# Attention-output loads in the routing stage: from a three-tile ring to whole-batch double buffering

A Trainium2 kernel in raw Bass, reviewed for correctness before it was run.

## The reference

~~~python
import numpy as np
import jax
import jax.numpy as jnp
def _softmax(x, axis=-1):
    return jax.nn.softmax(x, axis=axis)
def _gelu(x):
    return jax.nn.gelu(x, approximate=True)
def _silu(x):
    return jax.nn.silu(x)
def _sigmoid(x):
    return jax.nn.sigmoid(x)
def _layernorm(x, axis=-1, eps=1e-05):
    m = jnp.mean(x, axis=axis, keepdims=True)
    v = jnp.var(x, axis=axis, keepdims=True)
    return (x - m) / jnp.sqrt(v + eps)
def _scatter_add(tgt, idx, src, axis=0):
    return tgt.at[idx].add(src)
def _segment_sum(src, seg, n):
    return jax.ops.segment_sum(src, seg, n)
kernel_name = 'mk_early_fusion_d1_tok_img1024_r4_a8685e'
def setup_inputs(seed: int=0):
    np.random.seed(seed)
    _w = jnp.asarray
    def _rec_inputs():
        import jax
        import jax.numpy as jnp
        _rk = jax.random.key(seed)
        x = -0.00150118 + 0.499729 * jax.random.normal(jax.random.fold_in(_rk, 1), (8, 256, 64, 2), jnp.float32)
        txt = 0.00326275 + 2.8086 * jax.random.normal(jax.random.fold_in(_rk, 2), (8, 512, 256), jnp.float32)
        return (x, txt)
    x, txt = _rec_inputs()
    def _L0_tok_setup():
        import jax, jax.numpy as jnp
        import numpy as np
        import math
        H = 256
        N = 64
        CH = 1
        SEQ_L = 256
        key = jax.random.key(seed)
        k1, k2, k3, k4 = jax.random.split(key, 4)
        log_dt = jax.random.uniform(k1, (H,), dtype=jnp.float32, minval=math.log(0.001), maxval=math.log(0.1))
        inv_A_real = jnp.log(0.5 * jnp.ones((H, N), jnp.float32)) + 0.1 * jax.random.normal(k2, (H, N), dtype=jnp.float32)
        A_imag = jnp.broadcast_to(math.pi * jnp.arange(N, dtype=jnp.float32), (H, N)).copy()
        B_ri = jax.random.normal(k3, (H, N, 2), dtype=jnp.float32) * 0.5
        C_ri = jax.random.normal(k4, (CH, H, N, 2), dtype=jnp.float32) * 0.5
        return {'log_dt': log_dt, 'inv_A_real': inv_A_real, 'A_imag': A_imag, 'B_ri': B_ri, 'C_ri': C_ri, 'L': SEQ_L}
    _L0_tok_all = _L0_tok_setup()
    _L0_tok_in = {k: v for k, v in _L0_tok_all.items() if k in ('log_dt', 'inv_A_real', 'A_imag', 'B_ri')}
    del _L0_tok_all
    def _L0_attn_setup():
        import jax, jax.numpy as jnp
        import numpy as np
        H, KV, DH = (16, 4, 64)
        def _rotate_half(t):
            t1, t2 = (t[..., :DH // 2], t[..., DH // 2:])
            return jnp.concatenate([-t2, t1], axis=-1)
        key = jax.random.key(seed)
        k1, k2, k3, k4, k5 = jax.random.split(key, 5)
        B, L, D = (1, 1024, 256)
        s = 0.02
        return {'x': jax.random.normal(k1, (B, L, D), dtype=jnp.float32), 'Wq': jax.random.normal(k2, (D, H * DH), dtype=jnp.float32) * s, 'Wk': jax.random.normal(k3, (D, KV * DH), dtype=jnp.float32) * s, 'Wv': jax.random.normal(k4, (D, KV * DH), dtype=jnp.float32) * s, 'Wo': jax.random.normal(k5, (H * DH, D), dtype=jnp.float32) * s}
    _L0_attn_all = _L0_attn_setup()
    _L0_attn_in = {k: v for k, v in _L0_attn_all.items() if k in ('Wq', 'Wk', 'Wv', 'Wo')}
    del _L0_attn_all
    def _L0_ffn_setup():
        import jax, jax.numpy as jnp
        import numpy as np
        HIDDEN = 256
        NUM_EXPERTS = 8
        TOP_K = 2
        B, S = (4, 256)
        key = jax.random.key(seed)
        ks = jax.random.split(key, 8)
        H, E = (HIDDEN, NUM_EXPERTS)
        sc = lambda fan_in: 1.0 / np.sqrt(fan_in)
        x = jax.random.normal(ks[0], (B, S, H), dtype=jnp.float32)
        Wr = jax.random.uniform(ks[1], (H, E), minval=-sc(H), maxval=sc(H), dtype=jnp.float32)
        br = jax.random.uniform(ks[2], (E,), minval=-sc(H), maxval=sc(H), dtype=jnp.float32)
        W1 = jax.random.uniform(ks[3], (E, H, 2 * H), minval=-sc(H), maxval=sc(H), dtype=jnp.float32)
        b1 = jax.random.uniform(ks[4], (E, 2 * H), minval=-sc(H), maxval=sc(H), dtype=jnp.float32)
        W2 = jax.random.uniform(ks[5], (E, 2 * H, H), minval=-sc(2 * H), maxval=sc(2 * H), dtype=jnp.float32)
        b2 = jax.random.uniform(ks[6], (E, H), minval=-sc(2 * H), maxval=sc(2 * H), dtype=jnp.float32)
        return {'x': x, 'Wr': Wr, 'br': br, 'W1': W1, 'b1': b1, 'W2': W2, 'b2': b2}
    _L0_ffn_all = _L0_ffn_setup()
    _L0_ffn_in = {k: v for k, v in _L0_ffn_all.items() if k in ('Wr', 'br', 'W1', 'b1', 'W2', 'b2')}
    del _L0_ffn_all
    return {'x': x, 'txt': txt, 'L0_tok_log_dt': _L0_tok_in['log_dt'], 'L0_tok_inv_A_real': _L0_tok_in['inv_A_real'], 'L0_tok_A_imag': _L0_tok_in['A_imag'], 'L0_tok_B_ri': _L0_tok_in['B_ri'], 'L0_attn_Wq': _L0_attn_in['Wq'], 'L0_attn_Wk': _L0_attn_in['Wk'], 'L0_attn_Wv': _L0_attn_in['Wv'], 'L0_attn_Wo': _L0_attn_in['Wo'], 'L0_ffn_Wr': _L0_ffn_in['Wr'], 'L0_ffn_br': _L0_ffn_in['br'], 'L0_ffn_W1': _L0_ffn_in['W1'], 'L0_ffn_b1': _L0_ffn_in['b1'], 'L0_ffn_W2': _L0_ffn_in['W2'], 'L0_ffn_b2': _L0_ffn_in['b2']}
def reference(x, txt, L0_tok_log_dt, L0_tok_inv_A_real, L0_tok_A_imag, L0_tok_B_ri, L0_attn_Wq, L0_attn_Wk, L0_attn_Wv, L0_attn_Wo, L0_ffn_Wr, L0_ffn_br, L0_ffn_W1, L0_ffn_b1, L0_ffn_W2, L0_ffn_b2):
    import jax
    import jax.numpy as jnp
    def _L0_tok_ref(log_dt, inv_A_real, A_imag, B_ri, C_ri, L):
        import jax, jax.numpy as jnp
        import numpy as np
        import math
        H = 256
        N = 64
        CH = 1
        SEQ_L = 256
        dt = jnp.exp(log_dt)
        A = -jnp.exp(inv_A_real) + 1j * A_imag
        B = B_ri[..., 0] + 1j * B_ri[..., 1]
        C = C_ri[..., 0] + 1j * C_ri[..., 1]
        dtA = A * dt[:, None]
        dA = (1.0 + dtA / 2) / (1.0 - dtA / 2)
        C_term = C * B[None]
        log_dA = jnp.log(dA)
        V = jnp.exp(log_dA[:, :, None] * jnp.arange(L))
        K = 2.0 * jnp.einsum('chn,hnl->chl', C_term, V).real
        return K.astype(jnp.float32)
    def _L0_attn_ref(x, Wq, Wk, Wv, Wo):
        import jax, jax.numpy as jnp
        import numpy as np
        H, KV, DH = (16, 4, 64)
        def _rotate_half(t):
            t1, t2 = (t[..., :DH // 2], t[..., DH // 2:])
            return jnp.concatenate([-t2, t1], axis=-1)
        B, L, D = x.shape
        G = H // KV
        q = (x @ Wq).reshape(B, L, H, DH)
        k = (x @ Wk).reshape(B, L, KV, DH)
        v = (x @ Wv).reshape(B, L, KV, DH)
        inv_freq = 1.0 / 10000.0 ** (jnp.arange(0, DH, 2, dtype=jnp.float32) / DH)
        t = jnp.arange(L, dtype=jnp.float32)
        freqs = t[:, None] * inv_freq[None, :]
        emb = jnp.concatenate([freqs, freqs], axis=-1)[None, :, None, :]
        cos, sin = (jnp.cos(emb), jnp.sin(emb))
        q = q * cos + _rotate_half(q) * sin
        k = k * cos + _rotate_half(k) * sin
        qg = q.reshape(B, L, KV, G, DH)
        scale = DH ** (-0.5)
        attn = jnp.einsum('bqkgd,bskd->bkgqs', qg, k) * scale
        attn = jax.nn.softmax(attn, axis=-1)
        out = jnp.einsum('bkgqs,bskd->bqkgd', attn, v).reshape(B, L, H * DH)
        return out @ Wo
    def _L0_ffn_ref(x, Wr, br, W1, b1, W2, b2):
        import jax, jax.numpy as jnp
        import numpy as np
        HIDDEN = 256
        NUM_EXPERTS = 8
        TOP_K = 2
        B, S = (4, 256)
        B_, S_, H = x.shape
        xf = x.reshape(-1, H)
        logits = xf @ Wr + br
        topk_w, topk_idx = jax.lax.top_k(logits, TOP_K)
        topk_w = jax.nn.softmax(topk_w, axis=-1)
        gate = jnp.sum(jax.nn.one_hot(topk_idx, NUM_EXPERTS, dtype=xf.dtype) * topk_w[..., None], axis=1)
        h = jax.nn.relu(jnp.einsum('th,ehf->etf', xf, W1) + b1[:, None, :])
        y = jnp.einsum('etf,efh->eth', h, W2) + b2[:, None, :]
        out = jnp.einsum('te,eth->th', gate, y)
        return out.reshape(B_, S_, H)
    h = _L0_tok_ref(L0_tok_log_dt, L0_tok_inv_A_real, L0_tok_A_imag, L0_tok_B_ri, x, 256)
    h = jnp.concatenate([h, txt], axis=1)
    h = h + _L0_attn_ref(_layernorm(h, axis=-1), L0_attn_Wq, L0_attn_Wk, L0_attn_Wv, L0_attn_Wo)
    h = h + _L0_ffn_ref(_layernorm(h, axis=-1), L0_ffn_Wr, L0_ffn_br, L0_ffn_W1, L0_ffn_b1, L0_ffn_W2, L0_ffn_b2)
    return h
_drawn_inputs = setup_inputs
def setup_inputs(seed=0):
    import zlib
    import numpy as np
    out = dict(_drawn_inputs(seed))
    spreads = {}
    factors = {'L0_tok_inv_A_real': 2.679,
     'L0_attn_Wq': 8.0,
     'L0_attn_Wk': 8.0,
     'L0_attn_Wv': 8.0,
     'L0_attn_Wo': 8.0,
     'L0_ffn_br': 27.488,
     'L0_ffn_b1': 58.103,
     'L0_ffn_b2': 30.701,
     'L0_ffn_Wr': 2.799,
     'L0_ffn_W1': 3.988,
     'L0_ffn_W2': 3.003}
    for name, (base, spread) in spreads.items():
        noise = np.random.default_rng([zlib.crc32(name.encode()), seed]).standard_normal(out[name].shape)
        drawn = base * np.exp(spread * noise) if base else spread * noise
        out[name] = jnp.asarray(drawn.astype(out[name].dtype))
    for name, factor in factors.items():
        out[name] = (out[name] * factor).astype(out[name].dtype)
    return out
~~~

## The kernel before

This version passed the check below.

Parts that the change does not touch are left out, as marked.

~~~python
import math
from contextlib import ExitStack
import numpy as np
import concourse.bass as bass
from concourse import mybir
P = 128
NB, SEQ, D = 8, 768, 256
IMG, TXT = 256, 512
NS = 64
HEADS, KV, DH = 16, 4, 64
GH = HEADS // KV
TT = SEQ // P
IT = IMG // P
KC = D // P
TOK = NB * SEQ
NE, FF, TOPK = 8, 512, 2
FC = FF // P
EPS = 1e-5
LOADED = (5 * KC + 2) * 16
NIT = NB * KV
STRIDE = TOK + P
SLOTS = NE * STRIDE
NT = TOK * TOPK // P + NE
DX = D + 8
# ... lines 25 to 28 left out
ALU = mybir.AluOpType
ACT = mybir.ActivationFunctionType
AX = mybir.AxisListType
# ... lines 32 to 43 left out
def vandermonde(nc, sem, io, ident, img_d, acc2_d, wq, wk, wv, wr, br, loaded):
    AN, BN = 4, 64
    GM = NB * AN
    HH = IMG // P
    SL = 16
    SQUARE = [8, 16, 32]
    LOG2E, MAGIC = 1.4426950408889634, 12582912.0
    LN2HI, LN2LO = 0.693359375, -2.12194440e-4
    with ExitStack() as ctx:
        def sb(name, shape, dt=F32):
            return ctx.enter_context(nc.sbuf_tensor(name, shape, dt))
# ... lines 55 to 74 left out
        ps = ctx.enter_context(nc.psum_tensor("ps_v", [P, 8, 512], F32))
# ... lines 76 to 79 left out
        stored = sem("v_stored")
        zero = sb("v_zero", [P, SEQ // P * D])
        zero_ready, zeroed = sem("v_zero_ready"), sem("v_zeroed")
        id_ready, known, sq_ready = sem("v_id_ready"), sem("v_known"), sem("v_sq_ready")
        with nc.Block() as block:
            @block.sync
            def _(sp):
# ... lines 87 to 92 left out
                for c in range(KC):
                    rows = slice(P * c, P * c + P)
                    sp.dma_start(wv[:, c], io["Wv"][rows]).then_inc(loaded, 16)
                    for h in range(2):
                        half = slice(DH // 2 * h, DH // 2 * (h + 1))
                        for w, name in ((wk, "Wk"), (wq, "Wq")):
                            sp.dma_start(w[:, c, h].rearrange("p (x d) -> p x d", d=DH // 2),
                                         io[name][rows].rearrange("p (x d) -> p x d", d=DH)[:, :, half]).then_inc(loaded, 16)
                sp.dma_start(wr[:], io["Wr"].rearrange("(k p) n -> p k n", p=P)).then_inc(loaded, 16)
                sp.dma_start(br[:], io["br"].unsqueeze(0).to_broadcast([P, NE])).then_inc(loaded, 16)
# ... lines 103 to 112 left out
            def _(pool):
# ... lines 114 to 120 left out
                for b in range(NB):
                    pool.dma_start(acc2_d[SEQ * b:SEQ * b + SEQ, :].rearrange("(p t) d -> p (t d)", p=P), zero[:]).then_inc(zeroed, 16)
                pool.wait_ge(zeroed, 16 * NB)
            @block.scalar
            def _(act):
                act.wait_ge(loaded_a, 64)
                act.activation(nat[0][:], inva[:].rearrange("p a n -> p (a n)"), ACT.Exp).then_inc(exp_done, 1)
                for stage, k in enumerate(SQUARE):
                    act.wait_ge(known, stage + 1)
                    b = slice(k // 2 + 1, k + 1)
                    act.activation(square(0, k // 2), wre[:, :, b], ACT.Square)
                    act.activation(square(1, k // 2), wim[:, :, b], ACT.Square).then_inc(sq_ready, 1)
# ... lines 133 to 168 left out
            def _(v):
# ... lines 170 to 186 left out
                for hh in range(HH):
                    cols = slice(hh * NS, hh * NS + NS)
                    v.tensor_scalar(a[:, cols], e[:, cols], dt[:, hh:hh + 1], -0.5, ALU.mult, ALU.mult)
                    link(v.tensor_scalar(w[:, cols], aim[:, hh, :], dt[:, hh:hh + 1], 0.5, ALU.mult, ALU.mult))
# ... lines 191 to 224 left out
                for stage, k in enumerate(SQUARE):
                    v.nop().then_inc(known, 1)
                    odd, even = slice(k + 1, 2 * k, 2), slice(k + 2, 2 * k + 1, 2)
                    a, b = slice(k // 2, k), slice(k // 2 + 1, k + 1)
                    mark(v.scalar_tensor_tensor(out=wim[:, :, even], in0=wre[:, :, b], scalar=2.0, in1=wim[:, :, b], op0=ALU.mult, op1=ALU.mult))
                    cmul(wre[:, :, odd], wim[:, :, odd], wre[:, :, a], wim[:, :, a], wre[:, :, b], wim[:, :, b])
# ... lines 231 to 239 left out
                for q in range(4):
                    heads = slice(P // 4 * q, P // 4 * (q + 1))
                    shape = [P, P // 4, AN, NB]
                    t1, t2, t3, t4 = (tm[k][:, 0:AN * NB * P // 4].rearrange("p (h a c) -> p h a c", a=AN, c=NB) for k in range(4))
# ... lines 244 to 252 left out
def attention(nc, sem, io, ident, img_d, oT_d, wq, wk, wv, loaded):
    STEPS = GH * TT
    HALF = SEQ // 2
    QD = 32
    NQ, NJ = P // QD, SEQ // QD
    HALFSTEPS = STEPS // 2
    RING = 4
    HH = DH // 2
    TURN = [(0, 0), (0, 1), (1, 0), (1, 1)]
    Q_JOBS = [("q", c, h) for c, h in TURN]
    K_JOBS = [("k", c, h) for c, h in TURN]
    N_JOBS = [("n", n, 0) for n in range(3)]
    V_JOBS = [("v", n, 0) for n in range(TT // 2)]
    JOBS = [Q_JOBS, Q_JOBS + N_JOBS, Q_JOBS + K_JOBS, Q_JOBS + V_JOBS]
    FIRST = N_JOBS + K_JOBS + Q_JOBS + V_JOBS + Q_JOBS
    FIRST_AT = {"n": 0, "k": 3, "q": 7, "v": 11, "q1": 14}
    PER_BATCH = sum(len(u) for u in JOBS)
    JOB_AT = {0: [], 4: [17, 21, 23, 23], 7: [17, 19, 19, 21, 21, 23, 23], 8: [17, 17, 19, 19, 21, 21, 23, 23]}
    GROUP = 3
    GROUP_AT = {2 * n + 1: n for n in range(NJ // GROUP)}
    TURN_AT = {s: [s - 3, s - 2] for s in range(3, STEPS, 2)}
    TURN_AT[STEPS - 1] += [STEPS - 2, STEPS - 1]
    O_AT = {16: (0, 1), 17: (2, 3)}
    INV_AT = 17
    STATS_AT = [(KV - 2, 17), (KV - 2, 19), (KV - 2, 21), (KV - 1, 17), (KV - 1, 19), (KV - 1, 21)]
    STATS_1_AT = [(0, 17), (0, 17), (0, 19), (0, 19), (0, 21), (0, 21)]
    LINKS = 6
    NORMS = 2 * TT + 15
    Q_MOVES, K_MOVES, V_MOVES = 4 * GH, 4, NQ * NQ
    with ExitStack() as ctx:
        def sb(name, shape, dt=F32):
            return ctx.enter_context(nc.sbuf_tensor(name, shape, dt))
        table = sb("a_table", [P, 2, SEQ])
        x, st, mv = sb("a_x", [P, TT, D]), sb("a_st", [P, TT, 6]), sb("a_mv", [P, TT, 2])
        ve, y, y2 = sb("a_ve", [P, TT]), sb("a_y", [P, TT]), sb("a_y2", [P, TT])
        xT = sb("a_xT", [P, KC, SEQ])
        raw = sb("a_raw", [P, 4, 2, HALF])
        prod = sb("a_prod", [P, 4, HALF])
        qp, kp = sb("a_qp", [P, 2, SEQ]), sb("a_kp", [P, 2, SEQ])
        qT = sb("a_qT", [P, 2, GH, SEQ])
        kT = sb("a_kT", [P, 2, HALF])
        vraw, vrep = sb("a_vraw", [P, KV, TT, DH]), sb("a_vrep", [P, NQ, TT, DH])
        nmax, rsum = sb("a_nmax", [P, RING]), sb("a_rsum", [P, 2, STEPS])
        inv, invT = sb("a_inv", [P, QD]), sb("a_invT", [P, QD])
        invrow = sb("a_invrow", [P, 2, TT, NQ, QD])
        prob = sb("a_prob", [P, RING, SEQ])
        probT = sb("a_probT", [P, NJ, STEPS, QD])
        o = sb("a_o", [P, 2, TT, NQ, QD])
        inv_d = nc.dram_tensor("inv_d", (QD, NQ, QD), F32, kind="Internal").ap()
        S = ctx.enter_context(nc.psum_tensor("ps_s", [P, 2, 2, 512], F32))
        O = ctx.enter_context(nc.psum_tensor("ps_o", [P, NQ, 512], F32))
# ... lines 304 to 347 left out
        def keys(par, c, j, rows):
            half = slice(HALFSTEPS * c, HALFSTEPS * c + HALFSTEPS)
            return probT[rows, half, j, :] if par else probT[rows, j, half, :]
        def rotate(eng, job, c, number, scratch, made, free):
            done, base = part[job], number * LINKS
            tok = slice(HALF * c, HALF * c + HALF)
            slot = 2 * (job == "k") + c
            lower, upper, cos, sin = raw[:, slot, 0, :], raw[:, slot, 1, :], table[:, 0, tok], table[:, 1, tok]
            out = qp if job == "q" else kp
            eng.wait_ge(x_out, made)
# ... lines 358 to 360 left out
            if free:
                eng.wait_ge(*free)
            eng.tensor_tensor(out[:, 0, tok], scratch[0], scratch[1], ALU.subtract).then_inc(done, 1)
            eng.tensor_tensor(out[:, 1, tok], scratch[2], scratch[3], ALU.add).then_inc(done, 1)
            eng.wait_ge(done, base + LINKS)
        with nc.Block() as block:
            @block.sync
            def _(sp):
                def load(b):
                    sp.dma_start(x[:, 0:IT, :], img_d[b].rearrange("(t p) d -> p t d", p=P)).then_inc(x_in, 16)
                    sp.dma_start(x[:, IT:TT, :], io["txt"][b].rearrange("(t p) d -> p t d", p=P)).then_inc(x_in, 16)
# ... lines 372 to 401 left out
                def iteration(b, g):
                    i = b * KV + g
                    if first_it(i):
                        hold(sp, x_done, len(N_JOBS))
                        load(1)
                    if g == KV - 2 and b + 2 < NB:
                        hold(sp, x_done, job_no(b, 1, len(JOBS[1])))
                        load(b + 2)
                    if not last_it(i):
                        pause(sp, scores_ready, i * STEPS)
# ... lines 412 to 422 left out
                def drain():
                    move_inv(NIT - 1)
                    store(NIT - 1)
                    hold(sp, o_stored, NIT * 16)
                load(0)
                sp.dma_start(table[:], io["rotary"]).then_inc(table_in, 16)
                hold(sp, part["k"], 2 * LINKS)
# ... lines 430 to 433 left out
            def _(pe):
                def project(X, job, c, h, xn, g):
                    if job == "n":
                        for m in range(4):
                            k, t = (4 * c + m) // TT, (4 * c + m) % TT
                            last = pe.transpose(X[:, P * m:P * m + P], x[:, t, P * k:P * k + P], ident[:])
                    elif job == "v":
                        for t in range(2):
                            tok = slice(P * (2 * c + t), P * (2 * c + t) + P)
                            for k in range(KC):
                                last = pe.matmul(X[:, KV * DH * t:KV * DH * (t + 1)], xn[:, k, tok], wv[:, k, :], start=(k == 0), stop=(k == KC - 1))
                    else:
                        for k in range(KC):
# ... lines 447 to 449 left out
                def scores(b, g, s):
# ... lines 451 to 456 left out
                    for r in range(2):
                        rows = slice(DH * r, DH * r + DH)
                        last = pe.matmul(S[:, s % 2, r, 0:HALF], qT[rows, par, 2 * hp + c, P * t:P * t + P], kT[rows, par, :], start=True, stop=True)
                    last.then_inc(scores_ready, 1)
                def values(par, j):
                    for c in range(2):
                        for q in range(NQ):
                            rows = slice(QD * q, QD * q + QD)
                            last = pe.matmul(O[DH * c:DH * c + DH, q, 0:HALF], vrep[rows, j % NQ, j // NQ, :], keys(par, c, j, rows),
                                             start=(j == 0), stop=(j == NJ - 1))
# ... lines 467 to 475 left out
                def iteration(b, g):
                    i = b * KV + g
                    for s in range(STEPS):
# ... lines 479 to 481 left out
                        for n, (job, c, h) in jobs_at(b, g, s):
# ... lines 483 to 485 left out
                            if (job, c) == ("n", 0):
                                pe.wait_ge(norm_ready, b + 2)
                            project(O[:, n % NQ], job, c, h, xT, (g + 2) % KV)
                def drain():
                    for n in range(NJ // GROUP):
# ... lines 491 to 493 left out
                for n, (job, c, h) in enumerate(FIRST):
                    wait(pe, x_out, len(N_JOBS) if n == len(N_JOBS) else n - NQ + 1)
                    project(O[:, n % NQ], job, c, h, xT, 0 if n < FIRST_AT["q1"] else 1)
                pe.wait_ge(x_out, FIRST_AT["q1"])
                loop(pe, iteration, drain)
# ... lines 499 to 592 left out
                    link = k.link
                    def refine():
                        link(v.tensor_tensor(y2[:], y[:], y[:], ALU.mult))
                        link(v.tensor_tensor(y2[:], y2[:], ve[:], ALU.mult))
                        link(v.tensor_scalar(y2[:], y2[:], -0.5, 1.5, ALU.mult, ALU.add))
                        link(v.tensor_tensor(y[:], y[:], y2[:], ALU.mult))
                    if at == 0:
                        v.wait_ge(x_in, n * 32 + 32)
                        if n:
                            v.wait_ge(norm_ready, n)
                    if at < 2:
                        for t in range(TT // 2 * at, TT // 2 * (at + 1)):
                            k.mark(v.bn_stats(st[:, t, :], x[:, t, :]))
                    elif at == 2:
                        v.wait_ge(norm_dve, k.base + k.n)
                        for t in range(TT):
                            k.mark(v.bn_aggr(mv[:, t, :], st[:, t, :]))
                        v.wait_ge(norm_dve, k.base + k.n)
                        link(v.tensor_scalar(ve[:], mv[:, :, 1], EPS, None, ALU.add))
                    elif at == 3:
                        link(v.tensor_scalar(y[:].bitcast(I32), ve[:].bitcast(I32), 1, None, ALU.arith_shift_right))
                        link(v.tensor_scalar(y[:].bitcast(I32), y[:].bitcast(I32), -1.0, float(0x5f3759df), ALU.mult, ALU.add))
                        refine()
                    else:
                        refine()
                def maxima(i, s):
                    v.wait_ge(scores_ready, i * STEPS + s + 1)
                    v.tensor_reduce(nmax[:, s % RING:s % RING + 1], S[:, s % 2, :, 0:HALF], AX.XY, ALU.max, negate=True).then_inc(max_ready, 1)
                def turn(i, par, s):
                    v.wait_ge(exp_ready, i * STEPS + s + 1)
                    if not first_it(i):
                        v.wait_ge(pv_done, i * NJ + (s + 1 - NJ))
                    v.transpose(turned(par, s), prob[:, s % RING, :]).then_inc(t_ready, 1)
                def invert(i, par):
                    wait(v, inv_stored, i * (16 * NQ))
                    v.reciprocal(inv[:, 0:STEPS], rsum[:, par, :]).then_inc(inv_made, 1)
                    v.wait_ge(inv_made, i + 1)
                    v.transpose(invT[:], inv[:]).then_inc(inv_ready, 1)
                def iteration(b, g):
                    i, par = b * KV + g, g % 2
                    for s in range(STEPS):
                        maxima(i, s)
                        for n in TURN_AT.get(s, ()):
                            turn(i, par, n)
                        if s == INV_AT and not first_it(i):
                            invert(i - 1, 1 - par)
                        for n, at in stats_at(b, g, s):
                            stats(n, at)
                def drain():
                    invert(NIT - 1, 1)
                for at in range(6):
                    stats(0, at)
                v.memset(inv[:], 1.0).then_inc(set_ready, 1)
                v.wait_ge(set_ready, 1)
                v.wait_ge(table_in, 16)
                flat = probT[:].rearrange("p a b q -> p (a b q)")
                for c in range(2):
                    rotate(v, "k", c, c, [flat[:, HALF * n:HALF * n + HALF] for n in range(4)], FIRST_AT["k"] + 2 * c + 2, None)
                loop(v, iteration, drain)
def route(nc, sem, io, ident, img_d, oT_d, xs_d, acc_d, h1, run, base, exp_i, src_i, tail_i, held_by, wo, wr, br, weights, weights_in):
    w2, b1, b2 = weights
    with ExitStack() as ctx:
        def sb(name, shape, dt=F32):
            return ctx.enter_context(nc.sbuf_tensor(name, shape, dt))
        below, ones = sb("r_below", [P, P]), sb("r_ones", [P, P])
        eight = sb("r_eight", [P, NE])
        oT = sb("r_oT", [P, 3, KV, 2, P])
        st, mv = sb("r_st", [P, TT, 6]), sb("r_mv", [P, TT, 2])
        ve, sd, y, y2, rstd = (sb(f"r_s{n}", [P, TT]) for n in range(5))
        xn = sb("r_xn", [P, 2, TT, DX])
        xT = sb("r_xT", [P, KC, SEQ])
        lg, m8, i8 = sb("r_lg", [P, TT, NE]), sb("r_m8", [P, TT, 8]), sb("r_i8", [P, TT, 8], U32)
        top = sb("r_top", [P, TT, TOPK])
        hot = sb("r_hot", [P, TOPK, TT, NE])
        mask, off, slot = sb("r_mask", [P, TT, NE]), sb("r_off", [P, TT, NE]), sb("r_slot", [P, TT, NE])
        pick = sb("r_pick", [P, TOPK, TT, NE])
        posf = sb("r_posf", [P, TOPK, TT])
        idx = sb("r_idx", [P, 2, TOPK, TT], U32)
        gr = sb("r_gr", [P, TT])
        tile_no, pads = sb("r_tile_no", [P, NT]), sb("r_pads", [P, DX])
        tok_i = sb("r_tok_i", [P, NB, TT], I32)
        dl, ex, den = (sb(f"r_g{n}", [P, TT]) for n in range(3))
        A = ctx.enter_context(nc.psum_tensor("ps_ra", [P, 3, 512], F32))
        XT = ctx.enter_context(nc.psum_tensor("ps_rx", [P, 3, 512], F32))
        L = ctx.enter_context(nc.psum_tensor("ps_rl", [P, 512], F32))
        C = ctx.enter_context(nc.psum_tensor("ps_rc", [P, 2, TT, NE], F32))
        const, wo_in = sem("r_const"), sem("r_wo_in")
        h_in = [sem(f"r_h_in{q}") for q in range(2)]
        oT_in = [sem(f"r_oT_in{q}") for q in range(3)]
        oT_free, h1_ready, var_ready, sd_ready, xn_ready = (sem(f"r_{n}") for n in ("oT_free", "h1_ready", "var_ready", "sd_ready", "xn_ready"))
        rstd_ready, run_ready, xn_free = sem("r_rstd_ready"), sem("r_run_ready"), sem("r_xn_free")
        tr_done, xT_ready, lg_done = sem("r_tr_done"), sem("r_xT_ready"), sem("r_lg_done")
        mask_ready, count_done, gap_ready, ex_ready, idx_ready = (sem(f"r_{n}") for n in ("mask_ready", "count_done", "gap_ready", "ex_ready", "idx_ready"))
        table_dve, table_ready, zeroed = (sem(f"r_{n}") for n in ("table_dve", "table_ready", "zeroed"))
        h_stored = sem("r_h_stored")
        norm_dve, pick_dve, place_dve = sem("r_norm_dve"), sem("r_pick_dve"), sem("r_place_dve")
        scattered = [sem(f"r_scattered{q}") for q in range(2)]
        TURN_AT, LOGITS_AT = 2, 3
        NORM, PICK, PLACE = 2 * TT + 4, 2 * TT + 4, TT + 7
        def loop(iteration, drain, eng):
            iteration(0, 0)
            with eng.Fori(0, (NB - 2) // 2) as k:
                iteration(k * 2 + 1, 1)
                iteration(k * 2 + 2, 0)
            iteration(NB - 1, 1)
            drain()
        first = lambda b: isinstance(b, int) and b == 0
        with nc.Block() as block:
            @block.sync
            def _(sp):
                oT_b = oT_d.rearrange("(b g) p h s -> b p g h s", g=KV)
                sp.dma_start(wo[:], io["Wo"].rearrange("(k p) n -> p k n", p=P)).then_inc(wo_in, 16)
                sp.nop().then_inc(oT_free, 3)
                def load(b):
                    for t in range(TT):
                        sp.wait_ge(oT_free, b * TT + t + 1)
                        for g in range(KV):
                            sp.dma_start(oT[:, t % 3, g], oT_b[b][:, g, :, P * t:P * t + P]).then_inc(oT_in[t % 3], 16)
                assert NE == NB
                with sp.Fori(0, NB) as b:
                    load(b)
                    sp.dma_start(b1[:, b], io["b1"][b].rearrange("(c p) -> p c", p=P), allow_slow_non_contiguous=True).then_inc(weights_in, 16)
                    sp.dma_start(w2[:, b], io["W2"][b].rearrange("(c p) f -> p c f", p=P)).then_inc(weights_in, 16)
                    sp.dma_start(b2[:, b], io["b2"][b].unsqueeze(0).to_broadcast([P, D])).then_inc(weights_in, 16)
                sp.wait_ge(weights_in, 3 * NE * 16)
                sp.wait_ge(table_ready, 1)
                for x in range(NE):
                    row = sp.value_load(tail_i[0:1, x:x + 1], min_val=x * STRIDE, max_val=x * STRIDE + TOK)
                    sp.dma_start(xs_d[bass.ds(row, P), :], pads[:]).then_inc(zeroed, 16)
                sp.wait_ge(zeroed, 16 * NE)
                sp.wait_ge(h_stored, 16 * NB)
                for q in range(2):
                    sp.wait_ge(scattered[q], NB // 2 * TT * TOPK * 16)
            @block.gpsimd
            def _(pool):
                pool.memset(ones[:], 1.0).then_inc(const, 1)
                pool.wait_ge(const, 1)
                pool.affine_select(out=below[:], in_=ones[:], compare_op=ALU.is_gt, fill=0.0, base=0,
                                   pattern=[[1, P]], channel_multiplier=-1).then_inc(const, 1)
                pool.iota(eight[:], [[1, NE]], base=0, channel_multiplier=0, allow_small_or_imprecise_dtypes=True).then_inc(const, 1)
                pool.iota(base[:], [[STRIDE, NE]], base=0, channel_multiplier=0, allow_small_or_imprecise_dtypes=True).then_inc(const, 1)
                pool.iota(tile_no[:], [[1, NT]], base=0, channel_multiplier=0, allow_small_or_imprecise_dtypes=True).then_inc(const, 1)
                pool.memset(pads[:], 0.0).then_inc(const, 1)
                pool.memset(xn[:, :, :, D + 5:DX], 0.0).then_inc(const, 1)
                pool.iota(tok_i[:], [[SEQ, NB], [P, TT]], base=0, channel_multiplier=1).then_inc(const, 1)
                pool.wait_ge(const, 6)
                pool.memset(pads[:, D + 1:D + 1 + TOPK], -2.0).then_inc(const, 1)
                pool.iota(pads[:, D:D + 1].bitcast(I32), [[0, 1]], base=TOK, channel_multiplier=1).then_inc(const, 1)
                pool.nop().then_inc(xn_free, 2)
                with pool.Fori(0, NB // 2) as k:
                    for q in range(2):
                        hold(pool, idx_ready, k * 2 + q + 2)
                        for t in range(TT):
                            for e in range(TOPK):
                                pool.indirect_dma_start(out=xs_d, out_offset=bass.IndirectOffsetOnAxis(ap=idx[:, q, e, t:t + 1], axis=0),
                                                        in_=xn[:, q, t, :], in_offset=None).then_inc(scattered[q], 16)
                        pool.wait_ge(scattered[q], k * (TT * TOPK * 16) + TT * TOPK * 16)
                        pool.nop().then_inc(xn_free, 1)
            @block.tensor
            def _(pe):
                def project(b, t):
                    pe.wait_ge(oT_in[t % 3], b * (TT // 3 * KV * 16) + (t // 3 + 1) * KV * 16)
                    pe.wait_ge(h1_ready, b * TT + t + 1)
                    for c in range(KV * 2):
                        last = pe.matmul(A[:, t % 3, 0:D], oT[:, t % 3, c // 2, c % 2, :], wo[:, c, :], start=(c == 0), stop=(c == KV * 2 - 1))
                    last.then_inc(oT_free, 1)
                def turn(b, q):
                    pe.wait_ge(xn_ready, b + 1)
                    for n in range(3):
                        for m in range(4):
                            c, t = (4 * n + m) // TT, (4 * n + m) % TT
                            last = pe.transpose(XT[:, n, P * m:P * m + P], xn[:, q, t, P * c:P * c + P], ident[:])
                        last.then_inc(tr_done, 1)
                def logits(b):
                    pe.wait_ge(xT_ready, b * 3 + 3)
                    pe.wait_ge(mask_ready, b + 1)
                    for t in range(TT):
                        for c in range(KC):
                            last = pe.matmul(L[:, NE * t:NE * t + NE], xT[:, c, P * t:P * t + P], wr[:, c, :], start=(c == 0), stop=(c == KC - 1))
                    last.then_inc(lg_done, 1)
                def counts(b):
                    pe.wait_ge(mask_ready, b + 2)
                    pe.wait_ge(idx_ready, b + 1)
                    m = mask[:].rearrange("p t e -> p (t e)")
                    pe.matmul(C[:, 0].rearrange("p t e -> p (t e)"), below[:], m, start=True, stop=True)
                    pe.matmul(C[:, 1].rearrange("p t e -> p (t e)"), ones[:], m, start=True, stop=True).then_inc(count_done, 1)
                def iteration(b, q):
                    for t in range(TT):
                        project(b, t)
                        if not first(b) and t == TURN_AT:
                            turn(b - 1, 1 - q)
                        if not first(b) and t == LOGITS_AT:
                            logits(b - 1)
                    if not first(b):
                        counts(b - 1)
                def drain():
                    turn(NB - 1, 1)
                    logits(NB - 1)
                    counts(NB - 1)
                pe.wait_ge(const, 4)
                pe.wait_ge(wo_in, 16)
                loop(iteration, drain, pe)
            @block.scalar
            def _(act):
                def root(b):
                    act.wait_ge(var_ready, b + 1)
                    act.activation(sd[:], ve[:], ACT.Sqrt).then_inc(sd_ready, 1)
                def turned(b):
                    for n in range(3):
                        act.wait_ge(tr_done, b * 3 + n + 1)
                        act.activation(xT[:].rearrange("p c s -> p (c s)")[:, 512 * n:512 * n + 512], XT[:, n], ACT.Copy).then_inc(xT_ready, 1)
                def exp_gap(b):
                    act.wait_ge(gap_ready, b + 1)
                    act.activation(ex[:], dl[:], ACT.Exp).then_inc(ex_ready, 1)
                def store(b):
                    act.wait_ge(h1_ready, b * TT + (TT + 3))
                    act.dma_start(acc_d[bass.ds(b * SEQ, SEQ), :].rearrange("(t p) d -> p t d", p=P), h1[:, b]).then_inc(h_stored, 16)
                def load(b, q):
                    act.dma_start(h1[:, b, 0:IT, :], img_d[b].rearrange("(t p) d -> p t d", p=P)).then_inc(h_in[q], 16)
                    act.dma_start(h1[:, b, IT:TT, :], io["txt"][b].rearrange("(t p) d -> p t d", p=P)).then_inc(h_in[q], 16)
                def iteration(b, q):
                    if not first(b):
                        turned(b - 1)
                        if not isinstance(b, int):
                            load(b + 1, 1 - q)
                        exp_gap(b - 1)
                    root(b)
                    store(b)
                load(0, 0)
                load(1, 1)
                def drain():
                    turned(NB - 1)
                    exp_gap(NB - 1)
                loop(iteration, drain, act)
            @block.vector
            def _(v):
                def add(b, q, t):
                    if t == 0:
                        v.wait_ge(h_in[q], (b >> 1) * 32 + 32)
                    if t < TT:
                        v.wait_ge(oT_free, b * TT + t + 4)
                        v.tensor_tensor(h1[:, b, t, :], A[:, t % 3, 0:D], h1[:, b, t, :], ALU.add).then_inc(h1_ready, 1)
                    if t > 0:
                        hold(v, h1_ready, b * TT + t + 3)
                        v.bn_stats(st[:, t - 1, :], h1[:, b, t - 1, :]).then_inc(norm_dve, 1)
                def norm(b, q):
                    k = Tally(v, norm_dve, b * NORM)
                    k.n = TT
                    hold(v, norm_dve, k.base + k.n)
                    for t in range(TT):
                        k.mark(v.bn_aggr(mv[:, t, :], st[:, t, :]))
                    v.wait_ge(norm_dve, k.base + k.n)
                    v.tensor_scalar(ve[:], mv[:, :, 1], EPS, None, ALU.add).then_inc(var_ready, 1)
                    v.wait_ge(sd_ready, b + 1)
                    k.link(v.reciprocal(y[:], sd[:]))
# ... lines 848 to 946 left out
def experts(nc, sem, io, ident, xs_d, acc_d, acc2_d, exp_i, src_i, held_by, weights):
    RING = 4
    w2, b1, b2 = weights
    with ExitStack() as ctx:
        def sb(name, shape, dt=F32):
            return ctx.enter_context(nc.sbuf_tensor(name, shape, dt))
# ... lines 953 to 957 left out
        X = ctx.enter_context(nc.psum_tensor("ps_ex", [P, 2, 512], F32))
        H = ctx.enter_context(nc.psum_tensor("ps_eh", [P, 2, 512], F32))
        Y = ctx.enter_context(nc.psum_tensor("ps_ey", [P, 2, 512], F32))
# ... lines 961 to 968 left out
        def loop(eng, tile):
            for n in range(RING):
                tile(n, n)
            with eng.Fori(1, NT // RING - 1) as k:
                for n in range(RING):
                    tile(k * RING + n, n)
# ... lines 975 to 978 left out
        def at(table, j):
            return table[0:1, bass.ds(j, 1)]
        with nc.Block() as block:
            @block.sync
            def _(sp):
                def load(j, n):
                    row = sp.value_load(at(src_i, j), min_val=0, max_val=SLOTS - P)
                    sp.dma_start(x[:, n, :], xs_d[bass.ds(row, P), :]).then_inc(x_in[n], 16)
# ... lines 987 to 989 left out
                for n in range(RING):
                    load(n, n)
                    load_w1(n, n)
                def tile(j, n):
                    if more(j, RING):
                        hold(sp, xt_done, j + 1)
                        hold(sp, gate_ready, j + 1)
                        load(j + RING, n)
                        hold(sp, h_done, j + 1)
                        load_w1(j + RING, n)
# ... lines 1000 to 1099 left out
def program(nc, x, txt, log_dt, inv_A_real, A_imag, B_ri, Wq, Wk, Wv, Wo, Wr, br, W1, b1, W2, b2, rotary, out):
    io = dict(x=x, txt=txt, log_dt=log_dt, inv_A_real=inv_A_real, A_imag=A_imag, B_ri=B_ri, Wo=Wo, Wr=Wr, br=br,
              W1=W1, b1=b1, W2=W2, b2=b2, rotary=rotary, Wq=Wq, Wk=Wk, Wv=Wv)
    img_d = nc.dram_tensor("img_d", (NB, IMG, D), F32, kind="Internal").ap()
    oT_d = nc.dram_tensor("oT_d", (NIT, P, 2, SEQ), F32, kind="Internal").ap()
    acc_d = nc.dram_tensor("acc_d", (TOK + P, D), F32, kind="Internal").ap()
    acc2_d = nc.dram_tensor("acc2_d", (TOK + P, D), F32, kind="Internal").ap()
    xs_d = nc.dram_tensor("xs_d", (SLOTS, DX), F32, kind="Internal").ap()
    with ExitStack() as ctx:
        def sb(name, shape, dt=F32):
            return ctx.enter_context(nc.sbuf_tensor(name, shape, dt))
        def sem(name):
            return ctx.enter_context(nc.semaphore(name))
        ident = sb("ident", [P, P])
        wr, br = sb("wr", [P, KC, NE]), sb("br", [P, NE])
        with ExitStack() as held:
            def early(name, shape):
                return held.enter_context(nc.sbuf_tensor(name, shape, F32))
# ... lines 1118 to 1120 left out
            attention(nc, sem, io, ident, img_d, oT_d, wq, wk, wv, loaded)
        wo = sb("wo", [P, KV * 2, D])
        h1 = sb("h1", [P, NB, TT, D])
        run, base = sb("run", [P, NE]), sb("base", [P, NE])
        exp_i, src_i = sb("exp_i", [P, NT], I32), sb("src_i", [P, NT], I32)
        tail_i, held_by = sb("tail_i", [P, NE], I32), sb("held_by", [P, NT])
        with ExitStack() as held:
            def weight(name, shape):
                return held.enter_context(nc.sbuf_tensor(name, shape, F32))
            weights = (weight("ew2", [P, NE, FC, D]), weight("eb1", [P, NE, FC]), weight("eb2", [P, NE, D]))
            route(nc, sem, io, ident, img_d, oT_d, xs_d, acc_d, h1, run, base, exp_i, src_i, tail_i, held_by, wo, wr, br, weights, sem("weights_in"))
            experts(nc, sem, io, ident, xs_d, acc_d, acc2_d, exp_i, src_i, held_by, weights)
        with nc.Block() as block:
            copied = [sem(f"copied{b}") for b in range(NB)]
            summed = sem("summed")
            def rows(d, b):
                return d[SEQ * b:SEQ * b + SEQ, :].rearrange("(p t) d -> p (t d)", p=P)
            def place(b):
                return out[b].rearrange("(p t) d -> p (t d)", p=P)
# ... lines 1140 to 1149 left out
def rotary_tables():
    f = np.float32
    inv_freq = (f(1.0) / f(10000.0) ** (np.arange(0, DH, 2, dtype=f) / f(DH))).astype(f)
    angle = inv_freq[:, None] * np.arange(SEQ, dtype=f)[None, :]
    return np.ascontiguousarray(np.tile(np.stack([np.cos(angle), np.sin(angle)], 1), (P // (DH // 2), 1, 1)).astype(f))
_INS = ["x", "txt", "L0_tok_log_dt", "L0_tok_inv_A_real", "L0_tok_A_imag", "L0_tok_B_ri",
        "L0_attn_Wq", "L0_attn_Wk", "L0_attn_Wv", "L0_attn_Wo",
        "L0_ffn_Wr", "L0_ffn_br", "L0_ffn_W1", "L0_ffn_b1", "L0_ffn_W2", "L0_ffn_b2"]
def kernel(**inputs):
    import numpy as _np
    import concourse.bacc as _bacc
    from concourse import mybir as _mybir
    from concourse.bass_utils import run_bass_kernel_spmd as _run
    nc = _bacc.Bacc("TRN2", target_bir_lowering=False, num_devices=1)
    arrays, args = {}, []
    for name, a in [(n, inputs[n]) for n in _INS] + [("rotary", rotary_tables())]:
        a = _np.ascontiguousarray(a)
        arrays[f"in_{name}_dram"] = a
        args.append(nc.dram_tensor(f"in_{name}_dram", a.shape, _mybir.dt.from_np(a.dtype), kind="ExternalInput").ap())
    args.append(nc.dram_tensor("out_0_dram", (NB, SEQ, D), F32, kind="ExternalOutput").ap())
# ... lines 1170 to 1173 left out
~~~

## The change

The routing stage used to fetch the attention output one 128-token tile at a time through a ring of three, in 512-byte runs. This version keeps two whole batches of `oT` in SBUF and loads each batch as two halves of 384 tokens, so each run is 1536 bytes and there are fewer DMAs. The next batch is fetched while the current one is projected through `Wo`. The Sync loop is unrolled in Python, so the batch and slot numbers are constants there.

~~~diff
--- before.py
+++ after.py
@@ -655,9 +655,9 @@
         def sb(name, shape, dt=F32):
             return ctx.enter_context(nc.sbuf_tensor(name, shape, dt))
         below, ones = sb("r_below", [P, P]), sb("r_ones", [P, P])
         eight = sb("r_eight", [P, NE])
-        oT = sb("r_oT", [P, 3, KV, 2, P])
+        oT = sb("r_oT", [P, 2, KV, 2, SEQ])
         st, mv = sb("r_st", [P, TT, 6]), sb("r_mv", [P, TT, 2])
         ve, sd, y, y2, rstd = (sb(f"r_s{n}", [P, TT]) for n in range(5))
         xn = sb("r_xn", [P, 2, TT, DX])
         xT = sb("r_xT", [P, KC, SEQ])
@@ -677,9 +677,9 @@
         L = ctx.enter_context(nc.psum_tensor("ps_rl", [P, 512], F32))
         C = ctx.enter_context(nc.psum_tensor("ps_rc", [P, 2, TT, NE], F32))
         const, wo_in = sem("r_const"), sem("r_wo_in")
         h_in = [sem(f"r_h_in{q}") for q in range(2)]
-        oT_in = [sem(f"r_oT_in{q}") for q in range(3)]
+        oT_in = [sem(f"r_oT_in{q}") for q in range(2)]
         oT_free, h1_ready, var_ready, sd_ready, xn_ready = (sem(f"r_{n}") for n in ("oT_free", "h1_ready", "var_ready", "sd_ready", "xn_ready"))
         rstd_ready, run_ready, xn_free = sem("r_rstd_ready"), sem("r_run_ready"), sem("r_xn_free")
         tr_done, xT_ready, lg_done = sem("r_tr_done"), sem("r_xT_ready"), sem("r_lg_done")
         mask_ready, count_done, gap_ready, ex_ready, idx_ready = (sem(f"r_{n}") for n in ("mask_ready", "count_done", "gap_ready", "ex_ready", "idx_ready"))
@@ -702,16 +702,19 @@
             def _(sp):
                 oT_b = oT_d.rearrange("(b g) p h s -> b p g h s", g=KV)
                 sp.dma_start(wo[:], io["Wo"].rearrange("(k p) n -> p k n", p=P)).then_inc(wo_in, 16)
                 sp.nop().then_inc(oT_free, 3)
-                def load(b):
-                    for t in range(TT):
-                        sp.wait_ge(oT_free, b * TT + t + 1)
+                def load(b, q):
+                    for half in range(2):
+                        tok = slice(SEQ // 2 * half, SEQ // 2 * (half + 1))
                         for g in range(KV):
-                            sp.dma_start(oT[:, t % 3, g], oT_b[b][:, g, :, P * t:P * t + P]).then_inc(oT_in[t % 3], 16)
+                            sp.dma_start(oT[:, q, g, :, tok], oT_b[b][:, g, :, tok]).then_inc(oT_in[half], 16)
                 assert NE == NB
-                with sp.Fori(0, NB) as b:
-                    load(b)
+                load(0, 0)
+                for b in range(NB):
+                    if b + 1 < NB:
+                        sp.wait_ge(oT_free, b * TT + 3)
+                        load(b + 1, (b + 1) % 2)
                     sp.dma_start(b1[:, b], io["b1"][b].rearrange("(c p) -> p c", p=P), allow_slow_non_contiguous=True).then_inc(weights_in, 16)
                     sp.dma_start(w2[:, b], io["W2"][b].rearrange("(c p) f -> p c f", p=P)).then_inc(weights_in, 16)
                     sp.dma_start(b2[:, b], io["b2"][b].unsqueeze(0).to_broadcast([P, D])).then_inc(weights_in, 16)
                 sp.wait_ge(weights_in, 3 * NE * 16)
@@ -749,13 +752,13 @@
                         pool.wait_ge(scattered[q], k * (TT * TOPK * 16) + TT * TOPK * 16)
                         pool.nop().then_inc(xn_free, 1)
             @block.tensor
             def _(pe):
-                def project(b, t):
-                    pe.wait_ge(oT_in[t % 3], b * (TT // 3 * KV * 16) + (t // 3 + 1) * KV * 16)
+                def project(b, q, t):
+                    pe.wait_ge(oT_in[t // 3], b * (KV * 16) + KV * 16)
                     pe.wait_ge(h1_ready, b * TT + t + 1)
                     for c in range(KV * 2):
-                        last = pe.matmul(A[:, t % 3, 0:D], oT[:, t % 3, c // 2, c % 2, :], wo[:, c, :], start=(c == 0), stop=(c == KV * 2 - 1))
+                        last = pe.matmul(A[:, t % 3, 0:D], oT[:, q, c // 2, c % 2, P * t:P * t + P], wo[:, c, :], start=(c == 0), stop=(c == KV * 2 - 1))
                     last.then_inc(oT_free, 1)
                 def turn(b, q):
                     pe.wait_ge(xn_ready, b + 1)
                     for n in range(3):
@@ -777,9 +780,9 @@
                     pe.matmul(C[:, 0].rearrange("p t e -> p (t e)"), below[:], m, start=True, stop=True)
                     pe.matmul(C[:, 1].rearrange("p t e -> p (t e)"), ones[:], m, start=True, stop=True).then_inc(count_done, 1)
                 def iteration(b, q):
                     for t in range(TT):
-                        project(b, t)
+                        project(b, q, t)
                         if not first(b) and t == TURN_AT:
                             turn(b - 1, 1 - q)
                         if not first(b) and t == LOGITS_AT:
                             logits(b - 1)
~~~

## The check

The check is the build for the chip, then a run in the instruction-level simulator with its race detector on. The run must end, and the outputs must be finite and agree with the reference within bounds. The ways it can end:

A. it passes
B. a data race: two accesses to the same memory (SBUF, PSUM or DRAM) that nothing orders, a PSUM bank conflict among them
C. a semaphore race: a wait that different increments can meet, or an increment or clear that is not ordered with a wait and can change what the wait sees
D. deadlock or hang: instructions wait on each other for ever, whether the build finds the cycle, the simulator stops, or the run times out
E. NaN or inf turns up in an output or on the way
F. wrong values: finite, but they differ from the reference by more than the check allows
G. a read of memory that was never written or still holds another tile's data, or an access out of bounds
H. the build refuses the kernel: no space, an operand or instruction that the hardware rules do not allow, or a check of the builder such as low-precision accumulation
I. the chip stops the program with an error

## The review, before the run

**`oT_in`, the place that deserves the least trust.** Before, there was one semaphore per ring slot, `oT_in[t % 3]`. A slot was refilled only after `oT_free` showed that its previous tile had been projected. That projection had itself waited for the slot's count, so only one group of four DMAs was ever in flight on a semaphore.

Now the semaphore is chosen by half, `.then_inc(oT_in[half], 16)`, while the buffer is chosen by `q`. Both slots therefore feed the same two semaphores.

Trip `b = 0` on Sync runs as follows:
- `load(0, 0)` issues four DMAs on `oT_in[0]` and four on `oT_in[1]`.
- `sp.wait_ge(oT_free, b * TT + 3)` asks for 3, which `sp.nop().then_inc(oT_free, 3)` has already given.
- `load(1, 1)` then issues four more DMAs on each semaphore, with nothing having waited for the first group.

Up to 128 is now in flight on `oT_in[0]`. TensorE's first wait is `pe.wait_ge(oT_in[t // 3], b * (KV * 16) + KV * 16)`, which is 64. Three complete DMAs of batch 0 and one of batch 1 also make 64, as do partial counts from all eight.

The Trainium skill's DMA page says that completion is not FIFO per issuing engine. It also says that two in-flight DMAs sharing a semaphore can satisfy a threshold before the earlier one has landed. The wait does not prove that slot 0 is full.

Later trips have the same hole. `load(b + 1)` waits for `b * TT + 3`, meaning batches 0..b-1 are projected. That says nothing about `load(b)`, which was issued one trip earlier and has no completion wait of its own. The wait for `64b + 64` can be met by increments of batch b+1. Indexing the semaphores by slot, or by slot and half, would close this.

**Buffer reuse (WAR).** `load(b + 1)` overwrites the slot last read by batch b-1. `oT_free` starts at 3 and gains 1 per projection, so `6b + 3` means all of batches 0..b-1 are read. Safe.

**`oT_free` and the adds.** The add's `v.wait_ge(oT_free, b * TT + t + 4)` still equals 3 + 6b + t + 1. The initial 3 precedes the first load in Sync's order, and every later increment comes from TensorE in order. Safe.

**Totals and liveness.** Each `oT_in[half]` receives 8 × 64 = 512, and the last wait is 7 × 64 + 64 = 512. `load(b + 1)` needs only batches before b, so no cycle forms. The weight DMAs still reach `3 * NE * 16`. No hang.

**Shapes and indices.** `oT[:, q, g, :, tok]` and `oT_b[b][:, g, :, tok]` are both [128, 2, 384]. Tiles 0–2 lie in half 0 and tiles 3–5 in half 1, matching `t // 3`. TensorE's loop passes q = 0 for even b and 1 for odd b, matching `(b + 1) % 2`. The stationary slice `P * t:P * t + P` is 128 wide.

**SBUF space.** `oT` grows from 12,288 to 49,152 bytes per partition. With `h1` 49,152, `ew2` 32,768, `xn` 12,672, `wo` and `eb2` 8,192 each, `xT` 6,144 and the small tensors, the visible total is about 174 KB. That fits below roughly 208 KiB.

**PSUM.** The `A[:, t % 3]` banks are still guarded by `h1_ready` and `oT_free`. Unchanged and safe.

**Numerics.** The products and their order of accumulation are the same. Values would differ only if a stale read really happened. If the simulator completes DMAs in issue order, the values may well be right, and the fault would show only in the detector.

A detector that looks for ambiguous waits should stop at `oT_in`. One that reports only memory accesses would name TensorE's read of `oT` against Sync's DMA write.

A 0.12, B 0.10, C 0.71, D 0.02, E 0.01, F 0.01, G 0.01, H 0.02, I 0.00

Forecast: C

## The result

The version failed with a semaphore race.

~~~text
SemaphoreRace: PE (I-20922) waits for semaphore $149 r_oT_in0 >= 64, which can be met by SP (I-20592) (incremented it to 16), SP (I-20593) (incremented it to 32), SP (I-20594) (incremented it to 48), SP (I-20595) (incremented it to 64) and also by SP (I-20601) (incremented it to 80), SP (I-20602) (incremented it to 96), SP (I-20603) (incremented it to 112), SP (I-20604) (incremented it to 128): on hardware the wait may pass after either.
~~~

## The repair

A later version passed the same check. Against the failing version:

~~~diff
--- before.py
+++ after.py
@@ -672,19 +672,19 @@
         tile_no, pads = sb("r_tile_no", [P, NT]), sb("r_pads", [P, DX])
         tok_i = sb("r_tok_i", [P, NB, TT], I32)
         dl, ex, den = (sb(f"r_g{n}", [P, TT]) for n in range(3))
         A = ctx.enter_context(nc.psum_tensor("ps_ra", [P, 3, 512], F32))
         XT = ctx.enter_context(nc.psum_tensor("ps_rx", [P, 3, 512], F32))
         L = ctx.enter_context(nc.psum_tensor("ps_rl", [P, 512], F32))
         C = ctx.enter_context(nc.psum_tensor("ps_rc", [P, 2, TT, NE], F32))
         const, wo_in = sem("r_const"), sem("r_wo_in")
         h_in = [sem(f"r_h_in{q}") for q in range(2)]
-        oT_in = [sem(f"r_oT_in{q}") for q in range(2)]
+        oT_in = [sem(f"r_oT_in{q}") for q in range(4)]
         oT_free, h1_ready, var_ready, sd_ready, xn_ready = (sem(f"r_{n}") for n in ("oT_free", "h1_ready", "var_ready", "sd_ready", "xn_ready"))
         rstd_ready, run_ready, xn_free = sem("r_rstd_ready"), sem("r_run_ready"), sem("r_xn_free")
         tr_done, xT_ready, lg_done = sem("r_tr_done"), sem("r_xT_ready"), sem("r_lg_done")
         mask_ready, count_done, gap_ready, ex_ready, idx_ready = (sem(f"r_{n}") for n in ("mask_ready", "count_done", "gap_ready", "ex_ready", "idx_ready"))
         table_dve, table_ready, zeroed = (sem(f"r_{n}") for n in ("table_dve", "table_ready", "zeroed"))
         h_stored = sem("r_h_stored")
         norm_dve, pick_dve, place_dve = sem("r_norm_dve"), sem("r_pick_dve"), sem("r_place_dve")
         scattered = [sem(f"r_scattered{q}") for q in range(2)]
         TURN_AT, LOGITS_AT = 2, 3
@@ -701,19 +701,19 @@
             @block.sync
             def _(sp):
                 oT_b = oT_d.rearrange("(b g) p h s -> b p g h s", g=KV)
                 sp.dma_start(wo[:], io["Wo"].rearrange("(k p) n -> p k n", p=P)).then_inc(wo_in, 16)
                 sp.nop().then_inc(oT_free, 3)
                 def load(b, q):
                     for half in range(2):
                         tok = slice(SEQ // 2 * half, SEQ // 2 * (half + 1))
                         for g in range(KV):
-                            sp.dma_start(oT[:, q, g, :, tok], oT_b[b][:, g, :, tok]).then_inc(oT_in[half], 16)
+                            sp.dma_start(oT[:, q, g, :, tok], oT_b[b][:, g, :, tok]).then_inc(oT_in[2 * q + half], 16)
                 assert NE == NB
                 load(0, 0)
                 for b in range(NB):
                     if b + 1 < NB:
                         sp.wait_ge(oT_free, b * TT + 3)
                         load(b + 1, (b + 1) % 2)
                     sp.dma_start(b1[:, b], io["b1"][b].rearrange("(c p) -> p c", p=P), allow_slow_non_contiguous=True).then_inc(weights_in, 16)
                     sp.dma_start(w2[:, b], io["W2"][b].rearrange("(c p) f -> p c f", p=P)).then_inc(weights_in, 16)
                     sp.dma_start(b2[:, b], io["b2"][b].unsqueeze(0).to_broadcast([P, D])).then_inc(weights_in, 16)
@@ -748,19 +748,19 @@
                         for t in range(TT):
                             for e in range(TOPK):
                                 pool.indirect_dma_start(out=xs_d, out_offset=bass.IndirectOffsetOnAxis(ap=idx[:, q, e, t:t + 1], axis=0),
                                                         in_=xn[:, q, t, :], in_offset=None).then_inc(scattered[q], 16)
                         pool.wait_ge(scattered[q], k * (TT * TOPK * 16) + TT * TOPK * 16)
                         pool.nop().then_inc(xn_free, 1)
             @block.tensor
             def _(pe):
                 def project(b, q, t):
-                    pe.wait_ge(oT_in[t // 3], b * (KV * 16) + KV * 16)
+                    pe.wait_ge(oT_in[2 * q + t // 3], (b >> 1) * (KV * 16) + KV * 16)
                     pe.wait_ge(h1_ready, b * TT + t + 1)
                     for c in range(KV * 2):
                         last = pe.matmul(A[:, t % 3, 0:D], oT[:, q, c // 2, c % 2, P * t:P * t + P], wo[:, c, :], start=(c == 0), stop=(c == KV * 2 - 1))
                     last.then_inc(oT_free, 1)
                 def turn(b, q):
                     pe.wait_ge(xn_ready, b + 1)
                     for n in range(3):
                         for m in range(4):
                             c, t = (4 * n + m) // TT, (4 * n + m) % TT
~~~

## Which parts matter

Each of these was run through the same check:

- only the part of the repair at lines 681 to 681 (from `oT_in = [sem(f"r_oT_in{q}") for q in range(2)]`) of the failing version: failed with a semaphore race, as before
- only the part of the repair at lines 710 to 710 (from `sp.dma_start(oT[:, q, g, :, tok], oT_b[b][:, g, :, tok]).then_inc(oT_i`) of the failing version: was refused by the build ("IndexError: list index out of range /   line 1134, in program: route(nc, sem, io, ident, img_d, oT_d, xs_d, acc_d, h1, run, base, exp_i, src_i, tail_i, held_by, wo, wr, br, weights, sem("weights_in")) /   line 701, in route: @block.sync")
- only the part of the repair at lines 757 to 757 (from `pe.wait_ge(oT_in[t // 3], b * (KV * 16) + KV * 16)`) of the failing version: was refused by the build ("IndexError: list index out of range /   line 797, in _: loop(iteration, drain, pe) /   line 695, in loop: iteration(k * 2 + 1, 1)")
- the repair without its part at lines 681 to 681 (from `oT_in = [sem(f"r_oT_in{q}") for q in range(2)]`) of the failing version: was refused by the build ("IndexError: list index out of range /   line 1134, in program: route(nc, sem, io, ident, img_d, oT_d, xs_d, acc_d, h1, run, base, exp_i, src_i, tail_i, held_by, wo, wr, br, weights, sem("weights_in")) /   line 701, in route: @block.sync")
- the repair without its part at lines 710 to 710 (from `sp.dma_start(oT[:, q, g, :, tok], oT_b[b][:, g, :, tok]).then_inc(oT_i`) of the failing version: failed with a semaphore race, as before
- the repair without its part at lines 757 to 757 (from `pe.wait_ge(oT_in[t // 3], b * (KV * 16) + KV * 16)`) of the failing version: deadlocked ("DeadlockException: Deadlock detected! / simulate(): machine quiescent with 6 timeline(s) still parked — deadlock: /   core 0 I-20637: parked on SemWait { wait: SyncWait { sync_type: semaphore, id: 153, ant_name: Some("r_oT_free"), wait_mode: sem_ge_imm, wait_value: Some(21), wait_reg: None }, receive_overhead_ns: 0 }")

## Why

**The fault.** The ring of three had one semaphore per slot. The change picks the buffer by `q` but the semaphore by half: `sp.dma_start(oT[:, q, g, :, tok], ...).then_inc(oT_in[half], 16)`. Both slots of `oT` therefore count into the same `oT_in[0]` and `oT_in[1]`. The prefetch puts two batches in flight together.

**Order of events.**
- Sync issues `load(0, 0)`: four DMAs of 16 on `oT_in[0]` (16 to 64), then four on `oT_in[1]`.
- Trip `b = 0` reaches `sp.wait_ge(oT_free, b * TT + 3)`, which asks for 3. `sp.nop().then_inc(oT_free, 3)` has already given that.
- `load(1, 1)` follows and puts four more DMAs on `oT_in[0]` (80 to 128). Nothing between the two groups waits for the first to land.

TensorE waits with `pe.wait_ge(oT_in[t // 3], b * (KV * 16) + KV * 16)`. The value is 64 only for batch 0. The message lists exactly these two groups: four increments to 64, "and also by" four more to 128.

By the same arithmetic the hole recurs later. `load(b + 1)` is issued once batches up to b-1 are projected, so it can be in flight while TensorE waits `64b + 64` for batch b. The message names one wait; the later trips and `oT_in[1]` are not in it.

**The repair.** It has three lines that work as one:
- the list grows to four semaphores;
- the load counts into `oT_in[2 * q + half]`;
- the wait becomes `oT_in[2 * q + t // 3]` at `(b >> 1) * (KV * 16) + KV * 16`.

Each slot and half now has its own count. The next group on the same semaphore belongs to `load(b + 2)`. That stands behind `oT_free >= 6(b + 1) + 3`, so batches 0..b are projected, and each projection followed its own wait. Only one group per semaphore is in flight. Each semaphore ends at 4 × 64 = 256, and the last wait, at b = 7, is 3 × 64 + 64 = 256. This is a cure: the threshold now proves that its half of the slot is full.

**What the part runs decide.**
- Four semaphores alone change nothing, because the indices still stop at 1: same race.
- The new load index or the new wait index without the longer list gives `IndexError`.
- Without the new load index, Sync still counts both slots on two semaphores: same race.
- Without the new wait, the version deadlocks. `oT_in[0]` now counts even batches only, so 192 at batch 2 needs `load(4, 0)`. In Sync's order that load stands behind the trip `b = 3` wait, 3 × 6 + 3 = 21. Reaching 21 needs 18 projections, which includes batch 2. A wait for `r_oT_free` 21 is parked, as printed. That it is Sync's, and TensorE's place, are inferred from these counts.

So all three lines are needed. The `oT` shape, the half-batch slices, the unrolled Sync loop and the `oT_free` wait are unchanged by the repair. The cure relies on that wait to keep the groups on one semaphore apart.

**Not settled.** No run shows whether values would have differed. Keeping two semaphores and holding back `load(b + 1)` until batch b has been waited for would also order the groups, at the cost of some of the prefetch; not run.

## On a chip

Yes, it can do harm: the wait for batch 0 may pass while part of its slot has not landed, and TensorE would multiply stale bytes of `oT`. The Trainium skill's page on DMA rests this on a trn2 observation, where two in-flight DMAs sharing a semaphore let a wait pass early because each of up to 16 engines posts its own increment. No chip run of this kernel is shown.

## The review in hindsight

The review was right. The deciding step was to note that "the semaphore is chosen by half" while "the buffer is chosen by `q`", and then to trace trip `b = 0`. There the `oT_free` wait for 3 is already met, so 128 can be in flight against a wait for 64. It also proposed indexing by slot and half, which is what the repair does.

One illustration is loose: "Three complete DMAs of batch 0 and one of batch 1 also make 64". If every DMA uses all 16 engines, as a 128-partition tile does, each engine posts its increment for the fourth batch 0 DMA before one for batch 1. A whole batch 1 DMA would then not overtake it. A reachable case is a mixed one: eight engines at five increments and eight at three also make 64. The review does mention partial counts from all eight DMAs, so its conclusion stands.

## What to carry to other kernels

When a ring or double buffer is reshaped, check whether two DMA groups that are waited for separately can be in flight on one semaphore. Here the repair indexes the semaphore by slot and by half, and relies on the `oT_free` wait to keep a slot's refills apart. For each wait, list every increment that could already have been issued when it runs; if they exceed the threshold and nothing orders the later ones after the earlier ones, the wait does not prove which data landed. Check whether a wait meant to pace the loads is already satisfied by an initial credit, and what is then in flight. Change the list, the increment and the wait together: here partial versions gave the same race, an index error or a deadlock.
